# First version of a two-layer pre-norm graph-attention kernel: hand-written semaphores, five engine programs, 16 pipelined stages with a dynamic middle loop

A Trainium2 kernel in raw Bass, reviewed for correctness before it was run.

## The reference

~~~python
import numpy as np
import jax
import jax.numpy as jnp
def _softmax(x, axis=-1):
    return jax.nn.softmax(x, axis=axis)
def _gelu(x):
    return jax.nn.gelu(x, approximate=True)
def _silu(x):
    return jax.nn.silu(x)
def _sigmoid(x):
    return jax.nn.sigmoid(x)
def _layernorm(x, axis=-1, eps=1e-05):
    m = jnp.mean(x, axis=axis, keepdims=True)
    v = jnp.var(x, axis=axis, keepdims=True)
    return (x - m) / jnp.sqrt(v + eps)
def _scatter_add(tgt, idx, src, axis=0):
    return tgt.at[idx].add(src)
def _segment_sum(src, seg, n):
    return jax.ops.segment_sum(src, seg, n)
kernel_name = 'mk_adj_preln_d2_adj_r2_321b0d'
def setup_inputs(seed: int=0):
    np.random.seed(seed)
    _w = jnp.asarray
    def _rec_inputs():
        import jax
        import jax.numpy as jnp
        _gk = jax.random.key(seed)
        x = -0.0002928 + 1 * jax.random.normal(jax.random.fold_in(_gk, 1), (8, 1024, 128), jnp.float32)
        _a = jax.random.bernoulli(jax.random.fold_in(_gk, 2), 0.015625, (8, 1024, 1024))
        adj = _a.astype(jnp.int32)
        return (x, adj)
    x, adj = _rec_inputs()
    def _L0_gnn_setup():
        import jax, jax.numpy as jnp
        import numpy as np
        IN_F = 128
        OUT_F = 128
        ALPHA = 0.2
        def _xavier(key, shape, gain=1.414):
            fan_in, fan_out = (shape[0], shape[1])
            limit = gain * np.sqrt(6.0 / (fan_in + fan_out))
            return jax.random.uniform(key, shape, jnp.float32, -limit, limit)
        key = jax.random.key(seed)
        k1, k2, k3, k4 = jax.random.split(key, 4)
        B, N = (8, 1024)
        h = jax.random.normal(k1, (B, N, IN_F), jnp.float32)
        adj = jax.random.randint(k2, (B, N, N), 0, 2, jnp.int32)
        W = _xavier(k3, (IN_F, OUT_F))
        a = _xavier(k4, (2 * OUT_F, 1))
        return {'h': h, 'adj': adj, 'W': W, 'a': a}
    _L0_gnn_all = _L0_gnn_setup()
    _L0_gnn_in = {k: v for k, v in _L0_gnn_all.items() if k in ('W', 'a')}
    del _L0_gnn_all
    def _L1_gnn_setup():
        import jax, jax.numpy as jnp
        import numpy as np
        NEG_INF = -1000000000.0
        LEAKY_SLOPE = 0.2
        key = jax.random.key(seed)
        k1, k2, k3, k4 = jax.random.split(key, 4)
        B, N, D_in, D_out = (8, 1024, 128, 128)
        x = jax.random.normal(k1, (B, N, D_in), dtype=jnp.float32)
        adj_matrix = jax.random.randint(k2, (B, N, N), 0, 2, dtype=jnp.int32)
        W = jax.random.normal(k3, (D_out, D_in), dtype=jnp.float32) / np.sqrt(D_in)
        a = jax.random.normal(k4, (1, 2 * D_out), dtype=jnp.float32) / np.sqrt(2 * D_out)
        return {'x': x, 'adj_matrix': adj_matrix, 'W': W, 'a': a}
    _L1_gnn_all = _L1_gnn_setup()
    _L1_gnn_in = {k: v for k, v in _L1_gnn_all.items() if k in ('W', 'a')}
    del _L1_gnn_all
    return {'x': x, 'adj': adj, 'L0_gnn_W': _L0_gnn_in['W'], 'L0_gnn_a': _L0_gnn_in['a'], 'L1_gnn_W': _L1_gnn_in['W'], 'L1_gnn_a': _L1_gnn_in['a']}
def reference(x, adj, L0_gnn_W, L0_gnn_a, L1_gnn_W, L1_gnn_a):
    import jax
    import jax.numpy as jnp
    def _L0_gnn_ref(h, adj, W, a):
        import jax, jax.numpy as jnp
        import numpy as np
        IN_F = 128
        OUT_F = 128
        ALPHA = 0.2
        def _xavier(key, shape, gain=1.414):
            fan_in, fan_out = (shape[0], shape[1])
            limit = gain * np.sqrt(6.0 / (fan_in + fan_out))
            return jax.random.uniform(key, shape, jnp.float32, -limit, limit)
        Wh = jnp.einsum('bni,io->bno', h, W)
        a1 = a[:OUT_F, 0]
        a2 = a[OUT_F:, 0]
        e1 = Wh @ a1
        e2 = Wh @ a2
        e = e1[:, :, None] + e2[:, None, :]
        e = jnp.where(e > 0, e, ALPHA * e)
        neg = jnp.float32(-9000000000000000.0)
        scores = jnp.where(adj > 0, e, neg)
        attention = jax.nn.softmax(scores, axis=2)
        h_prime = jnp.einsum('bnm,bmo->bno', attention, Wh)
        return jax.nn.elu(h_prime)
    def _L1_gnn_ref(x, adj_matrix, W, a):
        import jax, jax.numpy as jnp
        import numpy as np
        NEG_INF = -1000000000.0
        LEAKY_SLOPE = 0.2
        h = jnp.einsum('bnd,od->bno', x, W)
        D = h.shape[-1]
        a_left, a_right = (a[0, :D], a[0, D:])
        e = (h @ a_left)[:, :, None] + (h @ a_right)[:, None, :]
        e = jnp.where(e > 0, e, LEAKY_SLOPE * e)
        e = jnp.where(adj_matrix == 0, NEG_INF, e)
        alpha = jax.nn.softmax(e, axis=-1)
        return jnp.einsum('bij,bjd->bid', alpha, h)
    h = jnp.maximum(_layernorm(x, axis=-1), 0.0)
    x = x + _L0_gnn_ref(h, adj, L0_gnn_W, L0_gnn_a)
    h = jnp.maximum(_layernorm(x, axis=-1), 0.0)
    x = x + _L1_gnn_ref(h, adj, L1_gnn_W, L1_gnn_a)
    return x
_drawn_inputs = setup_inputs
def setup_inputs(seed=0):
    import zlib
    import numpy as np
    out = dict(_drawn_inputs(seed))
    spreads = {}
    factors = {}
    for name, (base, spread) in spreads.items():
        noise = np.random.default_rng([zlib.crc32(name.encode()), seed]).standard_normal(out[name].shape)
        drawn = base * np.exp(spread * noise) if base else spread * noise
        out[name] = jnp.asarray(drawn.astype(out[name].dtype))
    for name, factor in factors.items():
        out[name] = (out[name] * factor).astype(out[name].dtype)
    return out
~~~

## The kernel

A first version; none has passed the check yet.

The kernel runs two residual graph-attention layers over eight batches as 16 stages, interleaving layer 0 of a later batch with layer 1 of an earlier one. While one stage does its masked attention matmuls, the next is transposed and projected, and the previous one is divided and added to its residual. The leaky-ReLU softmax is factored into per-source terms v and q and a per-target term r, so each tile needs one Relu activation and one add-then-min against the 0/1 adjacency. A tiny uniform term covers rows with no neighbour.

~~~python
from contextlib import ExitStack
import concourse.bass as bass
from concourse import mybir
P = 128
F32 = mybir.dt.float32
I32 = mybir.dt.int32
ALU = mybir.AluOpType
ACT = mybir.ActivationFunctionType
AX_X = mybir.AxisListType.X
SLOPE = 0.2
EPS = 1e-5
EMPTY = 2.0 ** -110
def gat_two_layers(nc, x, adj, w0, w0t, a0, w1, w1t, a1, out):
    B, T, _, N = adj.shape
    D = x.shape[2]
    C = D + 1
    E = D + 2
    BANK = 512
    NB = 3
    LAST = 2 * B - 1
    BUFS = 4
    bank_of = [(i // NB, i % NB) for i in range(T)]
    tiles_in = [NB, NB, T - 2 * NB]
    xv = x.rearrange("b (p t) d -> b p (t d)", t=T)
    ov = out.rearrange("b (p t) d -> b p (t d)", t=T)
    with ExitStack() as ctx:
        def sb(name, shape, dt=F32):
            return ctx.enter_context(nc.sbuf_tensor(name, shape, dt))
        def ps(name, shape):
            return ctx.enter_context(nc.psum_tensor(name, shape, F32))
        def sem(name):
            return ctx.enter_context(nc.semaphore(name))
        ident = sb("ident", [P, P])
        neg_half = sb("neg_half", [P, T])
        neg_one = sb("neg_one", [P, 1])
        gate = sb("gate", [P, 1])
        w_ext = sb("w_ext", [P, 2, E])
        w_tr = sb("w_tr", [P, 2, D])
        a_cols = sb("a_cols", [P, 2, 2])
        adj_sb = sb("adj_sb", [P, 2 * T * N], I32)
        x0 = sb("x0", [P, 2 * T * D])
        x1 = sb("x1", [P, 2 * T * D])
        stats = sb("stats", [P, T, 6])
        mean2 = sb("mean2", [P, T])
        mdiff = sb("mdiff", [P, T])
        m2sum = sb("m2sum", [P, T])
        mean = sb("mean", [P, T])
        between = sb("between", [P, T])
        var = sb("var", [P, T])
        vareps = sb("vareps", [P, T])
        rstd = sb("rstd", [P, T])
        xn = sb("xn", [P, T, D])
        hT = sb("hT", [P, T * P])
        hsum = sb("hsum", [P, 1])
        wh = sb("wh", [P, 2, T, C])
        ecol = sb("ecol", [P, T, 2])
        emax = sb("emax", [P, 1])
        cmax = sb("cmax", [P, 1])
        zrow = sb("zrow", [P, T])
        args = sb("args", [P, 3, T])
        vqr = sb("vqr", [P, 2, 3, T])
        negv = sb("negv", [P, 2, T])
        row_r = sb("row_r", [P, 2, N])
        uniform = sb("uniform", [P, 2, C])
        fbuf = sb("fbuf", [P, BUFS, N])
        pbuf = sb("pbuf", [P, BUFS, N])
        accs = sb("accs", [P, T, C])
        rec = sb("rec", [P, T])
        hp = sb("hp", [P, T, D])
        x0m = sb("x0m", [P, T * D])
        ex = sb("ex", [P, T * D])
        outb = sb("outb", [P, T * D])
        acc = ps("acc", [P, NB, BANK])
        prj = ps("prj", [P, NB, BANK])
        tp = ps("tp", [P, 2 * BANK])
        USUM = prj[:, NB - 1, tiles_in[-1] * E:tiles_in[-1] * E + D]
        w_in = sem("w_in")
        x_in = sem("x_in")
        adj_in = [sem(f"adj_in{t}") for t in range(T)]
        const_set = sem("const_set")
        wa_done = sem("wa_done")
        wext_ready = sem("wext_ready")
        bn_done = sem("bn_done")
        halves_done = sem("halves_done")
        mean_ready = sem("mean_ready")
        var_done = sem("var_done")
        vareps_ready = sem("vareps_ready")
        rstd_ready = sem("rstd_ready")
        centred = sem("centred")
        xn_ready = sem("xn_ready")
        tr_done = sem("tr_done")
        hT_ready = sem("hT_ready")
        prj_done = sem("prj_done")
        e_copied = sem("e_copied")
        wh_ready = sem("wh_ready")
        emax_ready = sem("emax_ready")
        emax_spread = sem("emax_spread")
        cmax_ready = sem("cmax_ready")
        z_ready = sem("z_ready")
        args_ready = sem("args_ready")
        vqr_ready = sem("vqr_ready")
        negv_ready = sem("negv_ready")
        r_spread = sem("r_spread")
        row_ready = sem("row_ready")
        f_ready = sem("f_ready")
        p_ready = sem("p_ready")
        p_used = sem("p_used")
        acc_done = sem("acc_done")
        acc_copied = sem("acc_copied")
        rec_ready = sem("rec_ready")
        hp_ready = sem("hp_ready")
        x0m_ready = sem("x0m_ready")
        ex_ready = sem("ex_ready")
        elu_ready = sem("elu_ready")
        x1_ready = sem("x1_ready")
        out_ready = sem("out_ready")
        out_stored = sem("out_stored")
        def x_at(buf, b):
            return buf[:, bass.ds((b % 2) * (T * D), T * D)]
        def x3_at(buf, b):
            return x_at(buf, b).rearrange("p (t d) -> p t d", t=T)
        def schedule(eng, stage, peel_in, peel_out):
            peel_in()
            stage(0, 0, 0, 0, None, 0, None, None)
            stage(1, 1, 0, 1, (0, 0), 1, [(2, 1, 0)], [(3, 0, 2)])
            stage(2, 0, 1, 0, (0, 1), 0, None, [(4, 1, 1)])
            with eng.Fori(1, B - 2) as k:
                stage(2 * k + 1, 1, 0, k + 1, (1, k - 1), 1, None, [(2 * k + 3, 0, k + 2)])
                stage(2 * k + 2, 0, 1, k, (0, k + 1), 0, None, [(2 * k + 4, 1, k + 1)])
            stage(LAST - 2, 1, 0, B - 1, (1, B - 3), 1, None, None)
            stage(LAST - 1, 0, 1, B - 2, (0, B - 1), 1, [(LAST, 1, B - 1)], None)
            stage(LAST, 1, 1, B - 1, (1, B - 2), None, None, None)
            peel_out()
        block = ctx.enter_context(nc.Block())
        @block.sync
        def _(sp):
            def load_x(b):
                sp.dma_start(x_at(x0, b), xv[b]).then_inc(x_in, 16)
            def load_adj(b, t):
                sp.dma_start(adj_sb[:, bass.ds((b % 2) * (T * N) + t * N, N)],
                             adj[b, t]).then_inc(adj_in[t], 16)
            def store(b):
                sp.wait_ge(out_ready, b + 1)
                sp.dma_start(ov[b], outb[:, :]).then_inc(out_stored, 16)
            def later_loads(k):
                sp.wait_ge(x1_ready, k + 1)
                load_x(k + 2)
            def later_adj(k):
                for t in range(T):
                    sp.wait_ge(p_ready, 8 * (2 * k + 2) + t + 1)
                    load_adj(k + 2, t)
            load_x(0)
            for l, (w, wt, a) in enumerate(((w0, w0t, a0), (w1, w1t, a1))):
                sp.dma_start(w_tr[:, l, :], wt).then_inc(w_in, 16)
                sp.dma_start(a_cols[:, l, :], a).then_inc(w_in, 16)
                sp.dma_start(w_ext[:, l, 0:D], w).then_inc(w_in, 16)
            for t in range(T):
                load_adj(0, t)
            sp.wait_ge(x_in, 16)
            load_x(1)
            for t in range(T):
                sp.wait_ge(adj_in[t], 16)
                load_adj(1, t)
            later_loads(0)
            later_adj(0)
            with sp.Fori(1, B - 2) as k:
                later_loads(k)
                store(k - 1)
                later_adj(k)
            for b in range(B - 3, B):
                store(b)
            sp.wait_ge(out_stored, 16 * B)
        @block.gpsimd
        def _(pool):
            def normalise(m, l, b):
                pool.wait_ge(vareps_ready, m + 1)
                nc.gpsimd.tensor_tensor(rstd[:, :], vareps[:, :], neg_half[:, :],
                                        ALU.pow).then_inc(rstd_ready, 1)
                if not isinstance(m, int) or m > 0:
                    pool.wait_ge(tr_done, m)
                src = x3_at(x1 if l else x0, b)
                nc.gpsimd.tensor_tensor(xn[:, :, :], src,
                                        mean[:, :].unsqueeze(2).to_broadcast([P, T, D]),
                                        ALU.subtract).then_inc(centred, 1)
                pool.wait_ge(rstd_ready, m + 1)
                pool.wait_ge(centred, m + 1)
                nc.gpsimd.tensor_tensor(xn[:, :, :], xn[:, :, :],
                                        rstd[:, :].unsqueeze(2).to_broadcast([P, T, D]),
                                        ALU.mult).then_inc(xn_ready, 1)
            def epilogue(e, l, b):
                pool.wait_ge(rec_ready, e + 1)
                if l == 1:
                    pool.wait_ge(x1_ready, b + 2 if not isinstance(b, int) else min(b + 2, B))
                    if isinstance(b, int) and b == B - 1:
                        pool.wait_ge(out_ready, b)
                elif isinstance(b, int) and b == 1:
                    pool.wait_ge(x1_ready, 1)
                elif not isinstance(b, int) or b > 1:
                    pool.wait_ge(out_ready, b - 1)
                nc.gpsimd.tensor_tensor(hp[:, :, :], accs[:, :, 0:D],
                                        rec[:, :].unsqueeze(2).to_broadcast([P, T, D]),
                                        ALU.mult).then_inc(hp_ready, 1)
                if l == 0:
                    if not isinstance(b, int) or b > 0:
                        pool.wait_ge(elu_ready, b)
                    pool.wait_ge(x_in, 16 * (b + 1))
                    nc.gpsimd.tensor_tensor(x0m[:, :], x_at(x0, b),
                                            neg_one[:, 0:1].to_broadcast([P, T * D]),
                                            ALU.add).then_inc(x0m_ready, 1)
                else:
                    if not isinstance(b, int) or b > 0:
                        pool.wait_ge(out_stored, 16 * b)
                    pool.wait_ge(hp_ready, e + 1)
                    nc.gpsimd.tensor_tensor(outb[:, :], hp[:, :, :].rearrange("p t d -> p (t d)"),
                                            x_at(x1, b),
                                            ALU.add).then_inc(out_ready, 1)
            def setup():
                nc.gpsimd.memset(ident[:, :], 0.0).then_inc(const_set, 1)
                pool.wait_ge(const_set, 1)
                nc.gpsimd.affine_select(out=ident[:, :], in_=ident[:, :],
                                        compare_op=ALU.not_equal, fill=1.0, base=0,
                                        pattern=[[-1, P]], channel_multiplier=1).then_inc(const_set, 1)
                nc.gpsimd.memset(neg_half[:, :], -0.5).then_inc(const_set, 1)
                nc.gpsimd.memset(neg_one[:, :], -1.0).then_inc(const_set, 1)
                nc.gpsimd.memset(wh[:, :, :, D:C], 1.0).then_inc(const_set, 1)
                nc.gpsimd.memset(uniform[:, :, D:C], EMPTY * N).then_inc(const_set, 1)
                pool.wait_ge(const_set, 6)
                normalise(0, 0, 0)
            def stage(n, g, l, b, epi, prep, norm_now, norm_next):
                if epi is not None:
                    epilogue(n - 1, *epi)
                if isinstance(n, int) and n == 0:
                    normalise(1, 0, 1)
                for item in (norm_now or []) + (norm_next or []):
                    normalise(*item)
            def last():
                epilogue(LAST, 1, B - 1)
            schedule(pool, stage, setup, last)
        @block.scalar
        def _(act):
            def relu_hT(m):
                act.wait_ge(tr_done, m + 1)
                nc.scalar.activation(hT[:, :], tp[:, :], ACT.Relu,
                                     accum_out=hsum[:, :]).then_inc(hT_ready, 1)
            def copy_wh(m, g):
                act.wait_ge(e_copied, 3 * m + 3)
                full = prj[:, 0:2, 0:NB * E].rearrange("p b (s e) -> p b s e", e=E)[:, :, :, 0:D]
                nc.scalar.activation(
                    wh[:, g, 0:2 * NB, 0:D].rearrange("p (b s) d -> p b s d", b=2), full,
                    ACT.Copy).then_inc(wh_ready, 1)
                part = prj[:, 2, 0:tiles_in[2] * E].rearrange("p (s e) -> p s e", e=E)[:, :, 0:D]
                nc.scalar.activation(wh[:, g, 2 * NB:T, 0:D], part, ACT.Copy).then_inc(wh_ready, 1)
            def exps(m, g):
                act.wait_ge(args_ready, m + 1)
                nc.scalar.activation(vqr[:, g, :, :], args[:, :, :], ACT.Exp).then_inc(vqr_ready, 1)
            def copy_row(m, g):
                act.wait_ge(r_spread, m + 1)
                nc.scalar.activation(row_r[:, g, :], tp[:, :], ACT.Copy).then_inc(row_ready, 1)
            def f_tile(n, g, t):
                if t == 0:
                    act.wait_ge(negv_ready, n + 1)
                    act.wait_ge(row_ready, n + 1)
                if not (isinstance(n, int) and 8 * n + t < BUFS):
                    act.wait_ge(p_ready, 8 * n + t - BUFS + 1)
                nc.scalar.activation(fbuf[:, t % BUFS, :], row_r[:, g, :], ACT.Relu,
                                     bias=negv[:, g, t:t + 1],
                                     scale=vqr[:, g, 1, t:t + 1]).then_inc(f_ready, 1)
            def elu_exp(e, b):
                act.wait_ge(hp_ready, e + 1)
                if not isinstance(b, int) or b > 0:
                    act.wait_ge(elu_ready, b)
                nc.scalar.activation(ex[:, :], hp[:, :, :].rearrange("p t d -> p (t d)"),
                                     ACT.Exp).then_inc(ex_ready, 1)
            def prepare(m, g):
                relu_hT(m)
                copy_wh(m, g)
                exps(m, g)
                copy_row(m, g)
            def stage(n, g, l, b, epi, prep, norm_now, norm_next):
                for t in range(T):
                    f_tile(n, g, t)
                    if t == 3 and epi is not None and epi[0] == 0 and norm_now:
                        elu_exp(n - 1, epi[1])
                    if prep is not None:
                        late = bool(norm_now)
                        if t == 3 + late:
                            relu_hT(n + 1)
                        if t == 4 + late:
                            copy_wh(n + 1, 1 - g)
                        if t == 5 + late:
                            exps(n + 1, 1 - g)
                        if t == 7:
                            copy_row(n + 1, 1 - g)
                    if t == 4 and epi is not None and epi[0] == 0 and not norm_now:
                        elu_exp(n - 1, epi[1])
            schedule(act, stage, lambda: prepare(0, 0), lambda: None)
        @block.vector
        def _(dve):
            def statistics(m, l, b):
                if l:
                    dve.wait_ge(x1_ready, b + 1)
                else:
                    dve.wait_ge(x_in, 16 * (b + 1))
                nc.vector.memset(gate[:, :], 0.0)
                src = x3_at(x1 if l else x0, b)
                for t in range(T):
                    st = nc.vector.bn_stats(stats[:, t, :], src[:, t, :])
                st.then_inc(bn_done, 1)
                dve.wait_ge(bn_done, m + 1)
                if not isinstance(m, int) or m > 0:
                    dve.wait_ge(xn_ready, m)
                nc.vector.tensor_tensor(mean2[:, :], stats[:, :, 1], stats[:, :, 4],
                                        ALU.add).then_inc(halves_done, 1)
                nc.vector.tensor_tensor(mdiff[:, :], stats[:, :, 1], stats[:, :, 4],
                                        ALU.subtract).then_inc(halves_done, 1)
                nc.vector.tensor_tensor(m2sum[:, :], stats[:, :, 2], stats[:, :, 5],
                                        ALU.add).then_inc(halves_done, 1)
                dve.wait_ge(halves_done, 3 * m + 3)
                nc.vector.tensor_scalar(mean[:, :], mean2[:, :], 0.5, None,
                                        ALU.mult).then_inc(mean_ready, 1)
                nc.vector.scalar_tensor_tensor(between[:, :], mdiff[:, :], 0.25, mdiff[:, :],
                                               ALU.mult, ALU.mult).then_inc(mean_ready, 1)
                dve.wait_ge(mean_ready, 2 * m + 2)
                nc.vector.scalar_tensor_tensor(var[:, :], m2sum[:, :], 1.0 / D, between[:, :],
                                               ALU.mult, ALU.add).then_inc(var_done, 1)
                dve.wait_ge(var_done, m + 1)
                nc.vector.tensor_scalar(vareps[:, :], var[:, :], EPS, None,
                                        ALU.add).then_inc(vareps_ready, 1)
            def copy_e(m, g):
                dve.wait_ge(prj_done, m + 1)
                full = prj[:, 0:2, 0:NB * E].rearrange("p b (s e) -> p b s e", e=E)[:, :, :, D:E]
                nc.vector.tensor_copy(ecol[:, 0:2 * NB, :].rearrange("p (b s) e -> p b s e", b=2),
                                      full).then_inc(e_copied, 1)
                part = prj[:, 2, 0:tiles_in[2] * E].rearrange("p (s e) -> p s e", e=E)[:, :, D:E]
                nc.vector.tensor_copy(ecol[:, 2 * NB:T, :], part).then_inc(e_copied, 1)
                nc.vector.tensor_scalar(uniform[:, g, 0:D], USUM, EMPTY, None,
                                        ALU.mult).then_inc(e_copied, 1)
                dve.wait_ge(e_copied, 3 * m + 3)
                nc.vector.tensor_reduce(emax[:, :], ecol[:, :, 1], AX_X, ALU.max).then_inc(emax_ready, 1)
            def exp_args(m):
                dve.wait_ge(emax_spread, m + 1)
                nc.vector.tensor_reduce(cmax[:, :], tp[:, 0:P], AX_X, ALU.max).then_inc(cmax_ready, 1)
                dve.wait_ge(cmax_ready, m + 1)
                nc.vector.tensor_scalar(zrow[:, :], ecol[:, :, 0], cmax[:, 0:1], 0.0, ALU.add,
                                        ALU.max).then_inc(z_ready, 1)
                nc.vector.tensor_scalar(args[:, 0, :], ecol[:, :, 1], cmax[:, 0:1], None,
                                        ALU.subtract)
                nc.vector.tensor_scalar(args[:, 1, :], ecol[:, :, 1], cmax[:, 0:1], SLOPE,
                                        ALU.subtract, ALU.mult)
                dve.wait_ge(z_ready, m + 1)
                nc.vector.tensor_scalar(args[:, 2, :], zrow[:, :], SLOPE - 1.0, None,
                                        ALU.mult).then_inc(args_ready, 1)
            def negate_v(m, g):
                dve.wait_ge(vqr_ready, m + 1)
                nc.vector.tensor_scalar(negv[:, g, :], vqr[:, g, 0, :], -1.0, None,
                                        ALU.mult).then_inc(negv_ready, 1)
            def mask(n, g, l, b, t):
                dve.wait_ge(f_ready, 8 * n + t + 1)
                if l == 0:
                    dve.wait_ge(adj_in[t], 16 * (b + 1))
                if not (isinstance(n, int) and 8 * n + t < BUFS):
                    dve.wait_ge(p_used, 8 * n + t - BUFS + 1)
                nc.vector.scalar_tensor_tensor(
                    pbuf[:, t % BUFS, :], fbuf[:, t % BUFS, :], vqr[:, g, 0, t:t + 1],
                    adj_sb[:, bass.ds((b % 2) * (T * N) + t * N, N)],
                    ALU.add, ALU.min).then_inc(p_ready, 1)
            def copy_acc(e, g, k):
                if k == 0 and not (isinstance(e, int) and e == 0):
                    dve.wait_ge(hp_ready, e)
                if k < 2:
                    dve.wait_ge(acc_done, 2 * e + k + 1)
                else:
                    dve.wait_ge(p_used, 8 * e + 8)
                w = tiles_in[k]
                nc.vector.tensor_tensor(
                    accs[:, k * NB:k * NB + w, :],
                    acc[:, k, 0:w * C].rearrange("p (s c) -> p s c", c=C),
                    uniform[:, g, :].unsqueeze(1).to_broadcast([P, w, C]),
                    ALU.add).then_inc(acc_copied, 1)
            def take_acc(e, g):
                for k in range(NB):
                    copy_acc(e, g, k)
                dve.wait_ge(acc_copied, NB * e + NB)
                nc.vector.reciprocal(rec[:, :], accs[:, :, D]).then_inc(rec_ready, 1)
            def elu_residual(b):
                dve.wait_ge(ex_ready, b + 1)
                dve.wait_ge(x0m_ready, b + 1)
                nc.vector.scalar_tensor_tensor(ex[:, :], ex[:, :], 1.0, x0m[:, :], ALU.min,
                                               ALU.add).then_inc(elu_ready, 1)
                dve.wait_ge(elu_ready, b + 1)
                if not isinstance(b, int) or b > 1:
                    dve.wait_ge(out_ready, b - 1)
                nc.vector.scalar_tensor_tensor(
                    x_at(x1, b), hp[:, :, :].rearrange("p t d -> p (t d)"), 0.0, ex[:, :],
                    ALU.max, ALU.add).then_inc(x1_ready, 1)
            def prepare(m, g):
                copy_e(m, g)
                exp_args(m)
                negate_v(m, g)
            def setup():
                statistics(0, 0, 0)
                dve.wait_ge(wa_done, 1)
                nc.vector.tensor_copy(w_ext[:, :, D:E],
                                      prj[:, 0, 0:4].rearrange("p (l e) -> p l e", l=2)
                                      ).then_inc(wext_ready, 1)
                prepare(0, 0)
            def stage(n, g, l, b, epi, prep, norm_now, norm_next):
                for t in range(T):
                    mask(n, g, l, b, t)
                    if t == 1 and epi is not None:
                        take_acc(n - 1, 1 - g)
                    if isinstance(n, int) and n == 0 and t == 0:
                        statistics(1, 0, 1)
                    if norm_now and t == 3:
                        elu_residual(epi[1])
                        statistics(*norm_now[0])
                    if prep is not None:
                        late = 2 * bool(norm_now)
                        if t == 3 + late:
                            copy_e(n + 1, 1 - g)
                        if t == 4 + late:
                            exp_args(n + 1)
                        if t == 5 + late:
                            negate_v(n + 1, 1 - g)
                    if t == 5 and epi is not None and epi[0] == 0 and not norm_now:
                        elu_residual(epi[1])
                    if t == 6 and norm_next:
                        statistics(*norm_next[0])
            schedule(dve, stage, setup, lambda: take_acc(LAST, 1))
        @block.tensor
        def _(pe):
            def transposes(m):
                pe.wait_ge(xn_ready, m + 1)
                if not isinstance(m, int) or m > 0:
                    pe.wait_ge(row_ready, m)
                for t in range(T):
                    mm = nc.tensor.transpose(tp[:, t * P:(t + 1) * P], xn[:, t, :], ident[:, :])
                mm.then_inc(tr_done, 1)
            def project(m, l):
                pe.wait_ge(hT_ready, m + 1)
                if not isinstance(m, int) or m > 0:
                    pe.wait_ge(wh_ready, 2 * m)
                for t, (k, s) in enumerate(bank_of):
                    nc.tensor.matmul(prj[:, k, s * E:(s + 1) * E], hT[:, t * P:(t + 1) * P],
                                     w_ext[:, l, :], start=(s == 0), stop=True,
                                     skip_group_check=True)
                nc.tensor.matmul(USUM, hsum[:, 0:1].to_broadcast([P, P]), w_ext[:, l, 0:D],
                                 start=False, stop=True, skip_group_check=True).then_inc(prj_done, 1)
            def spread_emax(m):
                pe.wait_ge(emax_ready, m + 1)
                nc.tensor.transpose(tp[:, 0:P], emax[:, 0:1].to_broadcast([P, P]),
                                    ident[:, :]).then_inc(emax_spread, 1)
            def spread_r(m, g):
                pe.wait_ge(vqr_ready, m + 1)
                for t in range(T):
                    mm = nc.tensor.transpose(tp[:, t * P:(t + 1) * P],
                                             vqr[:, g, 2, t:t + 1].to_broadcast([P, P]), ident[:, :])
                mm.then_inc(r_spread, 1)
            def attend(n, g, t):
                if t == 0:
                    pe.wait_ge(wh_ready, 2 * n + 2)
                pe.wait_ge(p_ready, 8 * n + t + 1)
                for i, (k, s) in enumerate(bank_of):
                    if t == 0 and s == 0 and not (isinstance(n, int) and n == 0):
                        pe.wait_ge(acc_copied, NB * (n - 1) + k + 1)
                    mm = nc.tensor.matmul(acc[:, k, s * C:(s + 1) * C],
                                          pbuf[:, t % BUFS, i * P:(i + 1) * P], wh[:, g, t, :],
                                          start=(t == 0 and s == 0), stop=(t == T - 1),
                                          skip_group_check=True)
                    if t == T - 1 and s == NB - 1:
                        mm.then_inc(acc_done, 1)
                mm.then_inc(p_used, 1)
            def setup():
                pe.wait_ge(w_in, 96)
                pe.wait_ge(const_set, 6)
                for l in range(2):
                    mm = nc.tensor.matmul(prj[:, 0, 2 * l:2 * l + 2], w_tr[:, l, :], a_cols[:, l, :],
                                          start=(l == 0), stop=True, skip_group_check=True)
                mm.then_inc(wa_done, 1)
                transposes(0)
                pe.wait_ge(wext_ready, 1)
                project(0, 0)
                spread_emax(0)
                spread_r(0, 0)
            def stage(n, g, l, b, epi, prep, norm_now, norm_next):
                late = 3 if norm_now else 0
                for t in range(T):
                    attend(n, g, t)
                    if prep is not None:
                        if t == 0 + late:
                            transposes(n + 1)
                        if t == 1 + late:
                            project(n + 1, prep)
                        if t == 3 + (late > 0) * 2:
                            spread_emax(n + 1)
                        if t == 4 + (late > 0) * 2:
                            spread_r(n + 1, 1 - g)
            schedule(pe, stage, setup, lambda: None)
def kernel(x, adj, L0_gnn_W, L0_gnn_a, L1_gnn_W, L1_gnn_a):
    import numpy as np
    import concourse.bacc as bacc
    from concourse.bass_utils import run_bass_kernel_spmd
    x = np.ascontiguousarray(x)
    b, n, d = x.shape
    t = n // P
    adj = np.asarray(adj).reshape(b, P, t, P, t).transpose(0, 4, 3, 2, 1).reshape(b, t, P, n)
    w0, w1 = np.asarray(L0_gnn_W), np.asarray(L1_gnn_W)
    ins = {
        "x": x, "adj": adj,
        "w0": w0, "w0t": w0.T, "a0": np.asarray(L0_gnn_a).reshape(2, d).T,
        "w1": w1.T, "w1t": w1, "a1": np.asarray(L1_gnn_a).reshape(2, d).T,
    }
    nc = bacc.Bacc("TRN2", target_bir_lowering=False, num_devices=1)
    arrays, aps = {}, []
    for name, a in ins.items():
        a = np.ascontiguousarray(a)
        arrays[f"in_{name}"] = a
        aps.append(nc.dram_tensor(f"in_{name}", a.shape, mybir.dt.from_np(a.dtype),
                                  kind="ExternalInput").ap())
    res = nc.dram_tensor("out_x", x.shape, F32, kind="ExternalOutput").ap()
    gat_two_layers(nc, *aps, res)
    r = run_bass_kernel_spmd(nc, [arrays], core_ids=[0])
    return r.results[0]["out_x"]
~~~

## The check

The check is the build for the chip, then a run in the instruction-level simulator with its race detector on. The run must end, and the outputs must be finite and agree with the reference within bounds. The ways it can end:

A. it passes
B. a data race: two accesses to the same memory (SBUF, PSUM or DRAM) that nothing orders, a PSUM bank conflict among them
C. a semaphore race: a wait that different increments can meet, or an increment or clear that is not ordered with a wait and can change what the wait sees
D. deadlock or hang: instructions wait on each other for ever, whether the build finds the cycle, the simulator stops, or the run times out
E. NaN or inf turns up in an output or on the way
F. wrong values: finite, but they differ from the reference by more than the check allows
G. a read of memory that was never written or still holds another tile's data, or an access out of bounds
H. the build refuses the kernel: no space, an operand or instruction that the hardware rules do not allow, or a check of the builder such as low-precision accumulation
I. the chip stops the program with an error

## The review, before the run

**Schedule.** `Fori(1, B - 2)` gives k = 1..5, so stages 3..12. With the peeled stages, each (layer, batch) pair appears once and g = n mod 2 throughout. Every `epi` names the pair of stage n-1. The normalisations come in order m = 0..15. The last prefetch is batch 7.

**Attention ring (4 slots).** ACT rewrites `fbuf` after `p_ready >= 8n+t-3`. DVE rewrites `pbuf` after the matching `p_used` value. Both name exactly the use four tiles earlier.

**acc banks.** Three groups of 129 columns make 387 of 512. `start=(t == 0 and s == 0)` clears the bank once, and the other groups then overwrite where the bits are clear. DVE reads banks 0 and 1 after `acc_done` 2e+1 and 2e+2, and bank 2 after `p_used` 8e+8. PE re-enters bank k only after `acc_copied >= 3(n-1)+k+1`. No bank is shared in flight.

**prj and tp.** Bank 2 of `prj` holds 260 + 128 = 388 columns. DVE reads `prj` first, ACT follows after `e_copied >= 3m+3`, and PE rewrites after `wh_ready >= 2m`. `tp` passes transposes → Relu → emax → cmax → r → row copy, each handed over by a semaphore; `transposes(m)` waits `row_ready >= m`. PSUM totals 3+3+2 = 8 banks.

**Double-buffered wh, vqr, negv, row_r.** The new half is written in stage n after stage n-1 finished with it. `take_acc` at t=1 waits for all matmuls of n-1 and precedes `copy_e`, which gates `copy_wh`. `exps` follows the last mask of n-1 through `args_ready`.

**Epilogue buffers: least trust.** `elu_exp` rewrites `ex` after only `elu_ready >= b`. That covers the in-place min/add of batch b-1, not the second instruction, which still reads `ex`. The missing edge comes through `hp_ready`. Before producing hp for (0,b), Pool ran the epilogue for (1,b-2), which waited `x1_ready >= b`. For b = 1 Pool waits `x1_ready >= 1` directly. For b = 7 the epilogue of (1,5) waited for 7. The same chain protects `hp`. `x1` waits `out_ready >= b-1`, and `outb` waits `out_stored >= 16b`.

**DMA counts.** `w_in` is awaited at the full 96. `x_in`, each `adj_in[t]` and `out_stored` never have two transfers unordered: `x1_ready >= 1` already follows a wait for `x_in >= 32`. Adjacency slots are refilled after tile t of stage 2k+2, their last reader.

**Deadlock.** In stage 1, f3 → elu_exp → elu_residual → statistics(2) → normalise(2) → transposes after attend 3 → relu_hT after f4 → project after attend 4 → copy_e after mask 5 → copy_wh. No link needs a later item of its own engine. Stage 14 is the same. In ordinary stages PE stops at `project` for `relu_hT` after f3, which needs only masks of the previous stage. The SP stores also precede the waits that need them.

**Same-engine dependencies.** `stats`, `mean2`, `var`, `cmax`, `zrow`, `accs`, `ex`, `rstd` and `xn` each have a wait between write and read.

**Numerics.** Dividing by exp(e1+c) gives max(v, q·r) with r = exp(-0.8·max(e1+c, 0)). If e1+c ≤ 0, then r = 1 and q ≥ v, which is still right. All weights are at most 1 up to rounding, so `min` with 0/1 adjacency is the mask. The bn_stats combination adds the squared half-difference of the means correctly. Adding 2^-110 times the column sums changes no row with a neighbour.

**Layout and space.** Node p·8+t matches the host transpose of `adj`, the columns of `hT` and `row_r`, and the output view. Buffers take about 161 KiB per partition, under the roughly 208 KiB that the Trainium skill's SBUF page gives as usable.

**Remaining doubt.** The builder must accept `pow` on GpSimd, an int32 operand beside fp32, zero-step stationary operands, and waits on loop expressions.

Chances: A 66%, B 9%, C 3%, D 4%, E 3%, F 4%, G 2%, H 8%, I 1%.

Forecast: A

## The result

The version passed the check.

## Why

The version passed, so the build accepted it, the run ended, the race detector found nothing and the values agreed. No run with a part left out is shown. The explanations below are read from the code, and the slips named are not run.

**acc banks.** `start=(t == 0 and s == 0)` clears a bank's written-bits once per stage. The bank's other groups find clear bits, overwrite at t = 0 and accumulate afterwards. With `start=(t == 0)` instead, group 1 would clear group 0's bits and group 2 would clear group 1's. In banks 0 and 1 the first two groups would then lose their t = 0 contribution. The Trainium skill's PSUM page describes this overwrite, and says that no error is raised.

**Emptying acc.** In stage n, `attend(n, ., 0)` waits for `acc_copied >= 3(n-1)+k+1`. DVE gives those increments in `take_acc`, placed after the mask at t = 1. Masks 0 to 3 need only `p_used` up to 8n, which the previous stage supplies. Mask 4 is the first that needs `p_used >= 8n+1`, from `attend` at t = 0. If `take_acc` came after mask 4 in DVE's program, DVE would wait at mask 4 or before it. PE would wait in its first `attend` for the later `take_acc`, and both would stop for ever.

**Adjacency.** `later_adj(k)` waits for `8 * (2 * k + 2) + t + 1`. Stage 2k+2 is (1, k), the last reader of that half. With 2k+1 in place of 2k+2 the load could replace batch k's adjacency before its layer-1 masks read it.

**Epilogue buffers.** `elu_ready >= b` alone does not protect `ex` from the second DVE read in `elu_residual`. Two longer chains do.

- Pool's layer-1 epilogue waits for `x1_ready` at b + 2, capped at 8, and comes before the next layer-0 `hp`. For b = 1 Pool waits for `x1_ready >= 1` directly.
- `hp_ready` also needs `rec_ready`, which DVE signals from a `take_acc` that lies after the earlier `elu_residual` in its own program.

The second chain does not rest on DVE completing in order: between that `elu_residual` and that `take_acc`, DVE's `statistics` for the same batch's layer 1 waits for its `x1_ready`. `args_ready` does rest on it: the writes of `args[:, 0, :]` and `args[:, 1, :]` carry no increment. So Pool's explicit `x1_ready` waits may be redundant for this hazard.

**Numbers.** For e1+c > 0, dividing the softmax weight by exp(e1+c) gives max(v, q·r). Otherwise r = 1 and q ≥ v leave only the common factor, which cancels. The weights stay at or below 1 up to rounding, so `ALU.min` with a 0/1 adjacency is a mask. Host transpose, `hT` columns and `row_r` all use node p·8+t.

**Not settled.** While they are finite and of ordinary size, the uniform term and `hsum` matter only in a row without neighbours. With density 1/64 and 1024 columns, such a row has probability about 1e-7, so among 8192 rows one is expected about 0.0008 times. In other rows 2^-110 times the column sums is below rounding, so an error of ordinary size in those sums would not show. Which of several overlapping waits are needed is not settled either.

## On a chip

Nothing shown is a run on a chip. From the code, ACT's reads of `args[:, 0, :]` and `args[:, 1, :]` rest on DVE writes being visible once a later DVE instruction has signalled; the Trainium skill's VectorE page warns that its drain is no data-visibility fence for a dependent read on the same engine, and does not settle this cross-engine case. How the chip executes `ALU.pow` on GpSimd and the zero-step stationary operands is also left open by what is shown.

## The review in hindsight

The forecast was right. The deciding step was to stop at the weakest wait, `elu_ready >= b`, and to look for what else covers the second read of `ex`, instead of calling a race at once. It followed Pool's program order back to the `x1_ready` waits and checked b = 1 and b = 7 apart.

One step was right but incomplete. "The missing edge comes through `hp_ready`" was traced only through Pool's explicit waits. The same `hp_ready` also depends on `rec_ready`, and `take_acc` follows the previous `elu_residual` and a wait for its `x1_ready` in DVE's program, so the place was safer than the review made it look.

The deadlock paragraph covered the preparation chain but did not work out the `acc_copied` handover, which limits how late `take_acc` may stand. The numerics paragraph did not say that the given inputs almost never exercise the uniform term.

The remaining doubts about the builder, at 8%, could not be closed from the code shown; the pass closed them for the build.

## What to carry to other kernels

When a wait covers only the first of two reads, follow every other wait of the same writer back through the other engines' program order before calling a race. In a ring of slots, count which tile first needs the current stage's releases, and check that whatever the releasing engine waits for comes before that tile. Several accumulation groups open at once in one PSUM bank on the same partitions cannot each use a clearing start; check that it stands on the first matmul issued there alone, as here, and that the groups use disjoint columns. A pass says little about a path that the drawn inputs almost never reach.
